# A change to a kernel

A Trainium2 kernel in raw Bass. Each change is traced through the code before it is run; then its result is given, and at the end why.

## The inputs

From the reference program:

~~~python
kernel_name = 'mk_xattn_ffn_d1_seqx_r4_11aa29'
~~~

The reference program's inputs, by name, type and shape:

~~~text
x: float32 [8, 512, 256]
ctx_2048: float32 [8, 512, 512]
mask_BxS2_fk1: float32 [8, 512]
L0_xattn_W_src: float32 [512, 512]
L0_xattn_b_src: float32 [512]
L0_xattn_W_tgt: float32 [256, 256]
L0_xattn_b_tgt: float32 [256]
L0_xattn_W_out: float32 [256, 512]
L0_xattn_b_out: float32 [256]
L0_ffn_gate_w: float32 [16, 256]
L0_ffn_w_gate: float32 [16, 256, 128]
L0_ffn_w_up: float32 [16, 256, 128]
L0_ffn_w_down: float32 [16, 128, 256]
L0_ffn_sw_gate: float32 [256, 128]
L0_ffn_sw_up: float32 [256, 128]
L0_ffn_sw_down: float32 [128, 256]
~~~

## The kernel

This version passes the check below. Parts that the changes do not touch are left out, as marked.

~~~python
from collections import Counter
from contextlib import ExitStack
import concourse.bass as bass
from concourse import mybir
F32 = mybir.dt.float32
F32R = mybir.dt.float32r
I32 = mybir.dt.int32
ALU = mybir.AluOpType
ACT = mybir.ActivationFunctionType
AX = mybir.AxisListType
B, S, D, F = 8, 512, 256, 512
HEADS, HD = 8, 32
E, H = 16, 128
NG = 2 * B
NU = 8 * NG
LN_EPS = 1e-5
# ... lines 17 to 23 stand in the diff
LAG = 2
NH = LAG + 1
N_LN1, N_LN2, N_GROWS, N_GATE = 24, 28, 18, 14
TODO = [(b, e) for b in range(B) for e in range(E + 1)]
def order():
    def chain(name, count, *key):
        return [(name, *key, i) for i in range(count)]
    out = []
    def run(c, k=None):
        k = len(c) if k is None else min(k, len(c))
        out.extend(c[:k])
        del c[:k]
    def pieces(g):
        if g >= NG:
            return []
        b, j = divmod(g, 2)
        own = [(0, [("q", g)]), (0.5, [("cut_q", g)]), (1.25, [("k", g)]),
               (1.5, [("cut_k", g), ("bias_row", g), ("stack", g, 0), ("stack", g, 1)] if g < 2 else
                [("cut_k", g), ("stack", g, 0), ("stack", g, 1)]),
               (3.5, [("stack", g, 2)]),
               (5.5, [("stack", g, 3)] if g < 2 else [("bias_row", g), ("stack", g, 3)]),
               (3, [("y", b, 0, j)]), (2, [("v", b, j)])]
        if j == 0:
            return [(0, [("mask_bias", b)]), *own]
        own.append((7.75, [("load_x", b + 2), ("load_mask", b + 2)] if b + 2 < B else []))
        if b + 1 < B:
            own += [((4.75, 5, 5.5, 6, 6.5, 7.5)[k], ahead(b + 1, k)) for k in range(6)]
        return own
    def ahead(b, part):
        if part >= 4:
            return [("turn_x", b, part - 4)]
# ... lines 55 to 60 stand in the diff
    run(ln, 8)
    out.append(("wt_hi",))
    out.extend(("ctx", 0, k) for k in range(4))
    out.append(("ws_hi",))
# ... lines 65 to 71 stand in the diff
    out += [("k", 0), ("cut_k", 0), ("bias_row", 0), *[("stack", 0, h) for h in range(4)]]
# ... lines 73 to 79 stand in the diff
        out.append(("scores", n))
    out += [("k", 1), ("cut_q", 1), ("cut_k", 1), ("load_mask", 2), ("bias_row", 1), ("stack", 1, 0), ("stack", 1, 1),
            *both_max(0, 3, range(4)), ("shift", 0, 1), ("stack", 1, 2), ("stack", 1, 3)]
    for k in range(6):
# ... lines 84 to 90 stand in the diff
        if g + 1 < NG:
            when = [(t, n // 2, n % 2) for n, t in enumerate((0, 0.5, 1, 1.5, 2.5, 3.5, 4.5, 5.5))]
            if g == 0:
                when = [(min(t + 1, 7), h, p) for t, h, p in when]
            for at, h, p in when:
                slots[at] += both_max(g + 1, h, (2 * p, 2 * p + 1))
            slots[2.5 if g else 3.5].append(("shift", g + 1, 0))
            slots[7.5].append(("shift", g + 1, 1))
        if g + 2 < NG:
# ... lines 100 to 109 stand in the diff
            slots[6].append(("early_w", 1))
            for n in range(3, 8):
                slots[n + 0.75] += norm[:7]
                del norm[:7]
        if g == NG - 1:
            slots[0].append(("early_w", 2))
            slots[1].append(("turn_x2", 0, 0))
            slots[2].append(("turn_x2", 0, 1))
            slots[3].append(("early_w", 3))
            slots[4].append(("early_w", 4))
            slots[5.75] += gating[:1]
# ... lines 121 to 143 stand in the diff
    def load_c(upto):
        nonlocal cb
        while cb < min(upto, B * E) and cb // E in turned:
            out.append(("load_c", cb))
# ... lines 148 to 188 left out
COUNT = {}
_seen = Counter()
for _step in ORDER:
# ... lines 192 to 199 stand in the diff
BANK_BEFORE = dict(zip(RING3[3:], RING3)) | dict(zip(RING2[2:], RING2))
class Waiter:
    def __init__(self, engine):
        self.engine, self.passed = engine, {}
    def wait_ge(self, sem, value):
        if self.passed.get(sem.name, 0) < value:
            self.passed[sem.name] = value
            self.engine.wait_ge(sem, value)
def hi3(ah, al, bh, bl):
    return [(ah, bh), (ah, bl), (al, bh)]
def f32(ap):
    return ap.bitcast(F32)
def build(nc, x, ctxT, mask, WsT, bs_k, bs_v, WtT, bt, WoT, bo, gate, wg, wu, wd, ident, out):
    cscr = nc.dram_tensor("combine_scratch", (B, E, S), F32, kind="Internal").ap()
    with ExitStack() as top:
        made = {}
        def sem(name):
            if name not in made:
                made[name] = top.enter_context(nc.semaphore(name))
            return made[name]
        P = [top.enter_context(nc.psum_tensor(f"ps{i}", [128, 512], F32)) for i in range(4)]
        STP = [top.enter_context(nc.psum_tensor(f"pst{i}", [128, 2, 512], F32)) for i in range(2)]
        GP = [P[0][:, :], P[1][:, :], STP[1][:, 0, :], STP[1][:, 1, :]]
        YP = STP[0]
        at_first_end = ORDER.index(("first_ends",))
        early_steps = set(ORDER[:at_first_end])
        def bank(step):
            return P[BANK[step] + (0 if step in early_steps else 2)][:, :]
# ... lines 228 to 230 left out
        ID = sb("ident_sb", [128, 128])
        X1 = sb("x1", [128, 4 * B, D])
# ... lines 233 to 236 left out
        s1 = maker(p1)
        early_at = -(-nc.sbuf_base // 32) * 32
        CR = s1("ctx_raw", [128, 4, S])
        CH, CL = s1("ctx_h", [128, 4, S], F32R), s1("ctx_l", [128, 4, S], F32R)
        WSh, WSl = s1("wsrc_h", [128, 4, 512], F32R), s1("wsrc_l", [128, 4, 512], F32R)
        WTh, WTl = s1("wtgt_h", [128, 2, D], F32R), s1("wtgt_l", [128, 2, D], F32R)
        FB = s1("f_buf", [128, 2, S])
        PH = {n: s1(f"{n}_h", [128, S], F32R) for n in "qk"}
        PL = {n: s1(f"{n}_l", [128, S], F32R) for n in "qk"}
# ... lines 246 to 273 stand in the diff
            size = 4
            for n in shape[1:]:
# ... lines 276 to 290 left out
        HHB, HLB = s2("hh", [128, NH, S], F32R), s2("hl", [128, NH, S], F32R)
# ... lines 292 to 294 left out
        DNh, DNl = (WX[:, :, 1024 + D * n:1024 + D * n + D] for n in range(2))
        def count(*step):
            return COUNT[step]
        def bank_free(step):
            s = BANK_BEFORE.get(step)
# ... lines 300 to 307 stand in the diff
                return sem("y_add"), COUNT[s]
            if kind == "max":
                return sem("max"), COUNT[s]
            if kind == "shift":
# ... lines 312 to 321 stand in the diff
                return sem("x2_lo"), COUNT[s]
            if kind == "gating":
                return sem("gating"), N_GATE * s[1] + 1
            if kind == "turn_c":
                return sem("ct"), COUNT[s]
            return sem("o_add"), COUNT[s]
        def stacked(g, h):
# ... lines 329 to 334 stand in the diff
            return sem(f"ld_mask{b % 2}"), 16 * (b // 2 + 1)
        def row_loaded(g):
            return sem(f"bias_row{g % 2}"), 16 * (g // 2 + 1)
# ... lines 338 to 345 left out
        SMALL = 16 * 5
# ... lines 347 to 352 left out
        def load_mask(e, b):
# ... lines 354 to 357 left out
        def rows(ap, n):
            return ap.rearrange("(a n) -> a n", a=1).to_broadcast([128, n])
        def sync_program(engine):
            sp = Waiter(engine)
# ... lines 362 to 367 left out
            for step in ORDER:
                kind = step[0]
                if kind == "first_loads":
                    load_x(engine, 0)
                    engine.dma_start(ID[:, :], ident).then_inc(sem("ld_ident"), 16)
                    engine.dma_start(ws_raw[0], WsT[0:256, :].rearrange("(k p) o -> p k o", p=128)).then_inc(
                        sem("ld_ws0"), 16)
# ... lines 375 to 381 stand in the diff
                    load_mask(engine, 1)
                    engine.dma_start(wo_raw, WoT.rearrange("(k p) o -> p k o", p=128)).then_inc(sem("ld_wo"), 16)
                elif kind == "load_x":
                    if step[1] == 2:
                        sp.wait_ge(sem("ln1"), LN1)
# ... lines 387 to 393 stand in the diff
                    sp.wait_ge(sem("ctx_lo"), 4 * b)
                    load_ctx(engine, b)
                elif kind == "bias_row":
                    g = step[1]
                    sp.wait_ge(sem("ones"), 3)
                    sp.wait_ge(sem("mask_bias"), g // 2 + 1)
# ... lines 400 to 403 left out
                elif kind == "stack":
                    _, g, h = step
                    z, r = g % 2, slice(32 * h, 32 * h + 32)
                    n = sem(f"stack{z}{h}")
                    sp.wait_ge(sem("q_lo"), g + 1)
                    sp.wait_ge(sem("k_lo"), g + 1)
# ... lines 410 to 415 left out
                elif kind == "shift":
                    _, g, a = step
                    sp.wait_ge(sem("nm"), COUNT[step])
# ... lines 419 to 423 left out
                    sp.wait_ge(sem("q_lo"), NG)
                    sp.wait_ge(sem("k_lo"), NG)
                    sp.wait_ge(sem("v_f"), 2 * B)
                    sp.wait_ge(sem("k"), NG)
                    sp.wait_ge(sem("y_add"), COUNT["y", B - 1, 0, 1])
                    sp.wait_ge(sem("x_bo"), B)
                    sp.wait_ge(sem("mask_bias"), B)
# ... lines 431 to 442 left out
                    sp.wait_ge(sem("ct"), b + 1)
# ... lines 444 to 460 left out
        def tensor_program(engine):
# ... lines 462 to 467 left out
            def turns(parts, done):
                for n, (dst, src) in enumerate(parts):
                    k = src.shape[0]
                    ins = engine.transpose(dst, src, ID[0:k, 0:k])
                ins.then_inc(done, 1)
            def own_bank(step):
                free = bank_free(step)
                if free is not None:
                    pe.wait_ge(*free)
                return bank(step)
            pe.wait_ge(sem("ld_ident"), 16)
            for step in ORDER:
# ... lines 480 to 482 left out
                    pe.wait_ge(sem("ln1"), LN1 * (b + 1))
# ... lines 484 to 490 left out
                    pe.wait_ge(sem("wt_lo"), 1)
# ... lines 492 to 499 left out
                    pe.wait_ge(sem("ws_lo"), 2)
# ... lines 501 to 506 left out
                    pe.wait_ge(sem("ws_lo"), 2)
# ... lines 508 to 520 left out
                        pe.wait_ge(sem("ut_lo"), 2 * (b + 1))
# ... lines 522 to 529 left out
                elif kind == "max":
                    _, g, h, q = step
# ... lines 532 to 534 left out
                    ps = own_bank(step)
                    engine.matmul(ps, QS[0:97, z, h, 128 * q:128 * q + 128], KS[0:97, z, h, :], start=True,
                                  stop=True).then_inc(sem("s_max"), 1)
                elif kind == "shift":
                    _, g, a = step
                    pe.wait_ge(sem("max"), COUNT["max", g, 2 * a + 1, 3])
                    ps = own_bank(step)
                    turns([(ps[0:2, 128 * q:128 * q + 128], MX[:, g % 2, q, 2 * a:2 * a + 2]) for q in range(4)],
                          sem("mx_t"))
                elif kind == "scores":
# ... lines 545 to 551 left out
                    if n >= 2:
                        pe.wait_ge(sem("exp"), n - 1)
                    for i in range(2):
                        ins = engine.matmul(STP[n % 2][:, i, :], KS[0:98, z, 2 * a + i, 128 * k:128 * k + 128],
# ... lines 556 to 583 stand in the diff
                    turns([(gb[:, k, :], GW[:, 128 * k:128 * k + 128]) for k in range(2)], sem("gate_t"))
                elif kind == "turn_x2":
                    _, b, j = step
                    pe.wait_ge(sem("ln2"), LN2 * (b + 1) - 3)
                    ps = own_bank(step)
                    turns([(ps[:, 128 * q:128 * q + 128], XM[:, q, 128 * j:128 * j + 128]) for q in range(4)], sem("x2_t"))
                elif kind == "gating" and step[2] == 0:
# ... lines 591 to 594 left out
                    for q in range(4):
                        tok = slice(128 * q, 128 * q + 128)
                        ins = mms(lp[:, q, :], [y for k in range(2) for y in
                                                hi3(X2h[:, b % 2, k, tok], X2l[:, b % 2, k, tok], GTh[:, k, :], GTl[:, k, :])])
                    ins.then_inc(sem("logit"), 1)
                elif kind == "turn_c":
                    b = step[1]
                    pe.wait_ge(sem("gating"), N_GATE * (b + 1))
# ... lines 603 to 612 stand in the diff
                    b, e = TODO[n]
                    z = b % 2
# ... lines 615 to 622 left out
                elif kind == "down":
# ... lines 624 to 629 left out
                    for j in range(2):
                        o = slice(128 * j, 128 * j + 128)
                        ins = mms(YP[:, j, :], hi3(DNh[:, e, o], DNl[:, e, o], HHB[:, w, :], HLB[:, w, :]),
                                  start=e == 0, stop=e == E)
                    ins.then_inc(sem("dn"), 1)
                elif kind == "store":
                    _, b, half = step
# ... lines 637 to 640 left out
        def scalar_program(engine):
            act = Waiter(engine)
            def copy(dst, src, func=ACT.Copy, **kw):
                return engine.activation(dst, src, func, **kw)
            for step in ORDER:
# ... lines 646 to 652 left out
                elif kind == "ctx":
                    _, b, k = step
# ... lines 655 to 664 left out
                    act.wait_ge(sem("ld_wo"), 16)
                    copy(WOh[:, :, :], wo_raw).then_inc(sem("wo_hi"), 1)
                elif kind == "turn_x":
                    _, b, j = step
                    act.wait_ge(sem("x_t"), 2 * b + j + 1)
                    if b > 0:
                        act.wait_ge(sem("y"), COUNT["y", b - 1, 0, 1])
                        act.wait_ge(sem("q"), 2 * b)
                    copy(XTh[:, j, :], bank(step)).then_inc(sem("xt_hi"), 1)
                elif kind == "cut_q":
                    g = step[1]
                    act.wait_ge(sem("q_f"), g + 1)
# ... lines 677 to 690 stand in the diff
                        prev = [s for s in ORDER if s[0] == "shift"][COUNT[step] - 2]
                        act.wait_ge(*nm_loaded(prev[1], prev[2]))
                    copy(NM[:, :], bank(step)[0:2, :], scale=-1.0).then_inc(sem("nm"), 1)
                elif kind == "scores":
# ... lines 695 to 718 stand in the diff
                        act.wait_ge(*bank_free(step))
                    copy(bank(step)[0:E, 0:D], GW[:, :], ACT.Square, accum_out=GN[:, :]).then_inc(sem("gate_sq"), 1)
                elif step == ("grows", N_GROWS - 1):
                    act.wait_ge(sem("gate_t"), 1)
                    gb = bank(step)[:, 0:2 * E].rearrange("p (k e) -> p k e", k=2)
                    copy(GTh[:, :, :], gb).then_inc(sem("gate_hi"), 1)
                elif kind == "second_starts":
                    act.wait_ge(sem("ctx_lo"), 4 * B)
                    act.wait_ge(sem("q_lo"), NG)
                    act.wait_ge(sem("k_lo"), NG)
                    act.wait_ge(sem("v_f"), 2 * B)
                    act.wait_ge(sem("k"), NG)
                    act.wait_ge(sem("y_add"), COUNT["y", B - 1, 0, 1])
                    act.wait_ge(sem("x_bo"), B)
# ... lines 733 to 740 left out
                elif kind == "turn_x2":
                    _, b, j = step
# ... lines 743 to 746 left out
                elif kind == "gating" and step[2] == 0:
                    b = step[1]
                    act.wait_ge(sem("gating"), N_GATE * b + 1)
                    copy(SC[:, :, :], LG[:, :, :], ACT.Tanh, scale=0.5).then_inc(sem("tanh"), 1)
                elif kind == "turn_c":
                    b = step[1]
                    act.wait_ge(sem("c_t"), b + 1)
                    if b > 0:
# ... lines 755 to 765 stand in the diff
                    if n >= 2:
                        act.wait_ge(sem("hq"), n - 1)
                    copy(SG[:, n % 2, :], GP[2 * n % 4], ACT.Silu).then_inc(sem("silu"), 1)
# ... lines 769 to 783 left out
        def rsqrt(dve, done, at, tag, v, y, i):
            a, b = small[tag, "a"][:, :], small[tag, "b"][:, :]
            dve.wait_ge(done, at)
            if i == 0:
                ins = dve.engine.tensor_scalar(a.bitcast(I32), v.bitcast(I32), 1, None, ALU.arith_shift_right)
            elif i == 1:
                ins = dve.engine.tensor_scalar(y.bitcast(I32), a.bitcast(I32), -1, RSQRT_SEED, ALU.mult, ALU.add)
            elif i % 3 == 2:
                ins = dve.engine.scalar_tensor_tensor(out=a, in0=y, scalar=-0.5, in1=y, op0=ALU.mult, op1=ALU.mult)
            elif i % 3 == 0:
                ins = dve.engine.tensor_tensor(b, a, v, ALU.mult)
# ... lines 795 to 797 left out
        def vector_program(engine):
            dve = Waiter(engine)
            for step in ORDER:
# ... lines 801 to 803 left out
                    at, done = LN1 * b + i, sem("ln1")
# ... lines 805 to 826 left out
                    engine.tensor_tensor(WTl[:, :, :], wt_raw, f32(WTh[:, :, :]), ALU.subtract).then_inc(sem("wt_lo"), 1)
# ... lines 828 to 832 left out
                            sem("ws_lo"), 1)
                elif kind == "mask_bias":
# ... lines 835 to 838 left out
                    engine.tensor_scalar(MR[:, b % 2, :], MB[96:97, b % 2, :], 0.0, MASKED, ALU.is_equal,
                                         ALU.mult).then_inc(sem("mask_bias"), 1)
                elif kind == "turn_x":
                    _, b, j = step
# ... lines 843 to 877 stand in the diff
                    dve.wait_ge(sem("y"), COUNT[step])
                    if part == 0:
                        dve.wait_ge(sem("x_bo"), b + 1)
                    else:
                        dve.wait_ge(sem("y_add"), COUNT["y", b, 0, half])
                    engine.tensor_tensor(xs, bank(step).rearrange("p (n d) -> p n d", n=2), xs, ALU.add).then_inc(
                        sem("y_add"), 1)
                elif kind == "max":
                    _, g, h, q = step
                    dve.wait_ge(sem("s_max"), COUNT[step])
# ... lines 888 to 911 stand in the diff
                        dve.wait_ge(sem("gate_sq"), 1)
                        engine.tensor_scalar(GN[:, :], GN[:, :], 1e-30, None, ALU.max).then_inc(done, 1)
# ... lines 914 to 927 left out
                    dve.wait_ge(sem("q_lo"), NG)
                    dve.wait_ge(sem("x_bo"), B)
# ... lines 930 to 978 left out
                elif kind == "gating":
                    _, b, i = step
                    done, base = sem("gating"), N_GATE * b
# ... lines 982 to 1000 left out
                    elif i == 11:
                        dve.wait_ge(done, base + 11)
                        engine.reciprocal(TS8[:, :, :], TS8[:, :, :]).then_inc(done, 1)
                    elif i == 12:
                        engine.tensor_tensor(SC[:, :, :], SC[:, :, :], REP[:, :, :], ALU.subtract).then_inc(done, 1)
                    elif i == 13:
                        dve.wait_ge(done, base + 13)
# ... lines 1008 to 1016 stand in the diff
                    b, e = TODO[n]
                    w = n % 2
# ... lines 1019 to 1031 left out
                elif kind == "store":
                    _, b, half = step
# ... lines 1034 to 1040 left out
        def gpsimd_program(engine):
            pool = Waiter(engine)
            for step in ORDER:
                kind = step[0]
                if kind == "ones":
                    engine.memset(f32(QS[96:98, :, :, :]), 1.0).then_inc(sem("ones"), 1)
# ... lines 1047 to 1064 stand in the diff
                    engine.tensor_tensor(WOl[:, :, :], wo_raw, f32(WOh[:, :, :]), ALU.subtract).then_inc(sem("wo_lo"), 1)
# ... lines 1066 to 1078 stand in the diff
                    gl = GUl[:, e].rearrange("p a k h -> p (a k) h")
                    pool.wait_ge(sem("w_hi"), 2 * i + 1)
                    engine.tensor_tensor(gl, WR[:, e % NR, 0:4, :], f32(gh), ALU.subtract).then_inc(sem("w_lo"), 1)
                    pool.wait_ge(sem("w_hi"), 2 * i + 2)
                    engine.tensor_tensor(DNl[:, e, :], WR[:, e % NR, 4:6, :].rearrange("p a b -> p (a b)"),
                                         f32(DNh[:, e, :]), ALU.subtract).then_inc(sem("w_lo"), 1)
# ... lines 1085 to 1091 left out
def kernel(x, ctx_2048, mask_BxS2_fk1, L0_xattn_W_src, L0_xattn_b_src, L0_xattn_W_tgt, L0_xattn_b_tgt,
# ... lines 1093 to 1099 left out
    ins = {
        "x": c(a(x).reshape(B * S, D)),
        "ctxT": c(a(ctx_2048).reshape(B * S, F).T),
# ... lines 1103 to 1109 stand in the diff
        "bo": c(a(L0_xattn_b_out)),
        "gate": c(a(L0_ffn_gate_w)),
# ... lines 1112 to 1123 left out
~~~

## The check

Each version is built for the chip and then run in the instruction-level simulator with its race detector on. The run must end, and the outputs must be finite and agree with the reference within bounds. A version can fail by a data race, a semaphore race, a deadlock, NaN or inf, wrong values, a read of memory that it has not written, or a refusal by the build. The simulator fills memory that was never written with NaN and refuses most reads of bytes that still belong to an earlier tile.

## Change 1, to the kernel above

~~~diff
--- before.py
+++ after.py
@@ -17,7 +17,8 @@
 L2_EPS = 1e-12
 MASKED = -1e30
 RSQRT_SEED = 0x5F3759DF
-NB = 4
+NB = 6
+SLOTS = (0, 1, 2, 3, 4, 5, 0, 1, 4, 5, 2, 3, 0, 1, 4, 5)
 NR = 3
 NC = 4
 NEARLY = 5
@@ -55,6 +56,8 @@
         return [("ctx", b, part)] + ([("load_ctx", b + 1)] if part == 3 and b + 1 < B else [])
     def both_max(g, h, qs):
         return [("max", g, h, q) for q in qs]
+    def ln1_of(b):
+        return chain("ln1", N_LN1, b) + [("x_bo", b)]
     out.append(("first_loads",))
     out.append(("ones",))
     ln = chain("ln1", N_LN1, 0)
@@ -65,7 +68,7 @@
     run(ln)
     out += [("load_x", 2), ("load_ctx", 1), ("wt_lo",), ("mask_bias", 0), ("turn_x", 0, 0), ("turn_x", 0, 1),
             ("ws_lo",), ("wo",)]
-    ln = chain("ln1", N_LN1, 1)
+    ln = ln1_of(1)
     run(ln, 6)
     out += [("q", 0), ("cut_q", 0)]
     run(ln, 10)
@@ -73,7 +76,7 @@
     for half in range(2):
         out.append(("v", 0, half))
         run(ln, 6)
-    out += [*both_max(0, 0, range(4)), ("y", 0, 0, 0), *both_max(0, 1, range(4)), ("y", 0, 0, 1), ("shift", 0, 0)]
+    out += [("bo",), ("x_bo", 0), *both_max(0, 0, range(4)), ("y", 0, 0, 0), *both_max(0, 1, range(4)), ("y", 0, 0, 1), ("shift", 0, 0)]
     run(ln)
     out += [*both_max(0, 2, range(4)), ("q", 1)]
     for n in range(2):
@@ -84,7 +87,6 @@
         out += ahead(1, k)
     grows = chain("grows", N_GROWS)
     norm, gating = chain("ln2", N_LN2, 0), chain("gating", N_GATE, 0)
-    late = []
     for g in range(NG):
         b, j = divmod(g, 2)
         slots = {n / 4: [] for n in range(32)}
@@ -100,10 +102,17 @@
             for at, p in pieces(g + 2):
                 slots[min(at + 2, 7.25) if g == 0 and at < 7.25 else at] += p
         if g > 0:
-            slots[5].append(("turn_u", (g - 1) // 2, (g - 1) % 2))
+            slots[0.5].append(("turn_s", g - 1))
+            slots[1.75] += [("turn_r", g - 1), ("cut_u", g - 1)]
+        slots[0.25].append(("e_add", g, 0, 0))
+        slots[1.25].append(("e_add", g, 0, 1))
+        slots[3.75].append(("e_add", g, 1, 0))
+        slots[5.25].append(("e_add", g, 1, 1))
+        slots[4.75].append(("attend", g, 0))
+        slots[7.25].append(("attend", g, 1))
         if j == 0 and b > 0:
-            slots[6].append(("y", b - 1, 1, 0))
-            slots[7].append(("y", b - 1, 1, 1))
+            slots[5].append(("y", b - 1, 1, 0))
+            slots[6].append(("y", b - 1, 1, 1))
         if g == NG - 2:
             slots[2.25].append(("second_starts",))
             slots[4].append(("early_w", 0))
@@ -121,23 +130,17 @@
             slots[6] += gating[1:6]
             slots[6.75] += gating[6:11]
             slots[7.5] += gating[11:]
-        c = grows if g == 1 else chain("ln1", N_LN1, b + 2) if j == 0 and b + 2 < B else []
+        c = grows if g == 1 else ln1_of(b + 2) if j == 0 and b + 2 < B else []
         for s in range(8):
             n = 8 * g + s
             out.extend(slots[s])
             if n + 2 < NU:
                 out.append(("scores", n + 2))
-            out.extend(slots[s + 0.25] + slots[s + 0.5])
-            out.append(("attend", n))
-            if late:
-                out.append(late.pop(0))
-            if n % 4 == 3:
-                late.append(("finish", n))
-            out.extend(slots[s + 0.75])
+            out.extend(slots[s + 0.25] + slots[s + 0.5] + slots[s + 0.75])
             run(c, 4)
         run(c)
-    out += late
-    out += [("turn_u", B - 1, 1), ("turn_c", 0), ("y", B - 1, 1, 0), ("y", B - 1, 1, 1), ("first_ends",)]
+    out += [("turn_s", NG - 1), ("turn_c", 0), ("turn_r", NG - 1), ("cut_u", NG - 1), ("y", B - 1, 1, 0),
+            ("y", B - 1, 1, 1), ("first_ends",)]
     cb, split = 0, NEARLY
     turned = {0}
     tail = []
@@ -192,8 +195,8 @@
     _seen[_step[0]] += 1
     COUNT[_step] = _seen[_step[0]]
 RING3 = [s for s in ORDER[:ORDER.index(("first_ends",))]
-         if s[0] in ("q", "k", "v", "y", "max", "shift", "turn_x", "turn_u", "finish", "turn_x2", "turn_c")
-         or s in (("gating", 0, 0), ("grows", 0), ("grows", N_GROWS - 1))]
+         if s[0] in ("q", "k", "v", "y", "max", "shift", "turn_x", "turn_s", "turn_r", "turn_x2", "turn_c", "bo")
+         or s[0] == "attend" and s[2] == 1 or s in (("gating", 0, 0), ("grows", 0), ("grows", N_GROWS - 1))]
 RING2 = [s for s in ORDER[ORDER.index(("first_ends",)):]
          if s[0] in ("turn_x2", "turn_c", "store") or (s[0] == "gating" and s[2] == 0)]
 BANK = {s: i % 3 for i, s in enumerate(RING3)} | {s: i % 2 for i, s in enumerate(RING2)}
@@ -246,28 +249,28 @@
         XTh, XTl = s1("xt_h", [128, 2, S], F32R), s1("xt_l", [128, 2, S], F32R)
         XN = s1("xn", [128, 4, D])
         MB = s1("mask_rows", [128, 2, S])
-        BV, BO = s1("bv_rows", [128, D]), s1("bo_rows", [128, D])
+        BVB, BO = s1("bv_cols", [128, 2, 128]), s1("bo_rows", [128, D])
         late_at = nc.sbuf_base
         WOh, WOl = s1("wout_h", [128, 4, D], F32R), s1("wout_l", [128, 4, D], F32R)
         QS, KS = s1("q_stack", [128, 2, 4, S], F32R), s1("k_stack", [128, 2, 4, S], F32R)
-        VB = s1("v_buf", [128, 2, 4, HEADS, 64])
+        VB = s1("v_buf", [128, 2, 4, HEADS, HD])
         EB = s1("e_buf", [128, NB, 2, S])
-        UB = s1("u_buf", [128, 4, D])
-        BK, BT = s1("bk", [128, 2]), s1("bt", [128, 2])
-        OS = s1("o_sb", [128, 2, S])
-        MR = s1("mask_bias_rows", [97, 2, S], F32R)[96:97, :, :]
+        ES = s1("e_sums", [128, 2, 2, S])
+        UB, OS, SS = s1("u_buf", [128, S]), s1("o_sb", [128, S]), s1("sum_sb", [128, S])
+        ON = s1("ones_sb", [128, 128])
+        BK, BT, BV = s1("bk", [128, 2]), s1("bt", [128, 2]), s1("bv", [128, 2])
+        shift_rows = s1("shift_rows", [97, 2, S], F32R)
+        MR, NM = shift_rows[96:97, :, :], shift_rows[0:2, 0, :]
         MX = s1("mx", [128, 2, 4, 4])
-        NM = s1("nm", [2, S], F32R)
         ST1, MV1, RS1 = s1("st1", [128, 4, 6]), s1("mv1", [128, 4, 2]), s1("rs1", [128, 4])
         VE1 = s1("ve1", [128, 4])
-        RU = s1("ru", [128, 4, 2, 1])
+        RU = s1("ru", [128, 4, 4, 1])
         GW = s1("gate_sb", [E, D])
         GN, GR = s1("gate_n", [E, 1]), s1("gate_r", [E, 1])
         UTh, UTl = s1("ut_h", [128, 2, S], F32R), s1("ut_l", [128, 2, S], F32R)
         wt_raw = EB[:, 0, :, :].rearrange("p a b -> p (a b)")[:, 0:512].rearrange("p (k o) -> p k o", k=2)
         wo_raw = EB[:, 1, :, :].rearrange("p a b -> p (a b)").rearrange("p (k o) -> p k o", k=4)
-        ws_raw = [FB[:, :, :].rearrange("p a b -> p (a b)").rearrange("p (k o) -> p k o", k=2),
-                  UB[:, :, :].rearrange("p t d -> p (t d)").rearrange("p (k o) -> p k o", k=2)]
+        ws_raw = [EB[:, n, :, :].rearrange("p a b -> p (a b)").rearrange("p (k o) -> p k o", k=2) for n in (2, 3)]
         place = [early_at]
         def s2(name, shape, dt=F32):
             t = nc.alloc_sbuf_tensor_at(name, shape, dt, offset=place[0])
@@ -300,8 +303,12 @@
             if s is None:
                 return None
             kind = s[0]
-            if kind in ("q", "k"):
-                return sem(f"{kind}_f"), COUNT[s]
+            if kind == "q":
+                return sem("q_f"), COUNT[s]
+            if kind == "k":
+                return sem("k_lo"), COUNT[s]
+            if kind == "bo":
+                return sem("bo"), 1
             if kind == "v":
                 return sem("v_f"), COUNT[s]
             if kind == "y":
@@ -312,10 +319,12 @@
                 return sem("nm"), COUNT[s]
             if kind == "turn_x":
                 return sem("xt_lo"), COUNT[s]
-            if kind == "turn_u":
-                return sem("ut_lo"), COUNT[s]
-            if kind == "finish":
-                return sem("o_norm"), 2 * COUNT[s]
+            if kind == "attend":
+                return sem("s_sb"), s[1] + 1
+            if kind == "turn_s":
+                return sem("recip"), COUNT[s]
+            if kind == "turn_r":
+                return sem("u_norm"), COUNT[s]
             if kind == "grows":
                 return (sem("gate_sq"), 1) if s[1] == 0 else (sem("gate_lo"), 1)
             if kind == "turn_x2":
@@ -329,6 +338,8 @@
             return sem(f"stack{g % 2}{h}"), 96 * (g // 2 + 1)
         def scores_done(g, h):
             return sem("s_t"), COUNT["scores", 8 * g + 4 * (h // 2) + 3]
+        def burst_done(g, part):
+            return sem("av"), 2 * g + part + 1
         def x_loaded(b):
             return sem(f"ld_x{b % 2}"), 16 * (b // 2 + 1)
         def mask_loaded(b):
@@ -375,7 +386,7 @@
                     engine.dma_start(ws_raw[1], WsT[256:512, :].rearrange("(k p) o -> p k o", p=128)).then_inc(
                         sem("ld_ws1"), 16)
                     load_mask(engine, 0)
-                    for dst, src in ((BT, bt), (BK, bs_k), (BV, rows(bs_v, D)), (BO, rows(bo, D)),
+                    for dst, src in ((BT, bt), (BK, bs_k), (BV, bs_v), (BO, rows(bo, D)),
                                      (GW, gate)):
                         engine.dma_start(dst[:, :], src).then_inc(sem("ld_small"), 16)
                     load_x(engine, 1)
@@ -387,7 +398,8 @@
                     load_x(engine, step[1])
                 elif kind == "load_mask":
                     b = step[1]
-                    sp.wait_ge(sem("k_f"), count("k", 2 * b - 3))
+                    sp.wait_ge(sem("q_f"), count("q", 2 * b - 3))
+                    sp.wait_ge(sem("mask_bias"), b - 1)
                     load_mask(engine, b)
                 elif kind == "load_ctx":
                     b = step[1]
@@ -556,28 +568,45 @@
                                             QS[0:98, z, 2 * a + i, :], start=True, stop=True)
                     ins.then_inc(sem("s_t"), 1)
                 elif kind == "attend":
-                    n = step[1]
-                    g, a, k = n // 8, n // 4 % 2, n % 4
-                    b, hh = g // 2, 4 * (g % 2) + 2 * a
+                    _, g, part = step
+                    b, hh = g // 2, 4 * (g % 2)
                     pe.wait_ge(sem("v_f"), 2 * (b + 1))
-                    pe.wait_ge(sem("exp"), n + 1)
-                    if k == 0 and n >= 4:
-                        pe.wait_ge(sem("o_sb"), n // 4)
-                    for i in range(2):
-                        ins = engine.matmul(P[3][64 * i:64 * i + 64, :], VB[:, b % 2, k, hh + i, :],
-                                            EB[:, n % NB, i, :], start=k == 0, stop=k == 3)
+                    if part == 0 and g > 0:
+                        pe.wait_ge(sem("o_sb"), g)
+                    for k in (0, 1) if part == 0 else (2, 3):
+                        pe.wait_ge(sem("exp"), 8 * g + 4 + k + 1)
+                        for i in range(4):
+                            ins = engine.matmul(P[3][32 * i:32 * i + 32, :], VB[:, b % 2, k, hh + i, :],
+                                                EB[:, SLOTS[(8 * g + 4 * (i // 2) + k) % 16], i % 2, :],
+                                                start=k == 0, stop=k == 3)
+                    if part == 1:
+                        ps = own_bank(step)
+                        for i in range(4):
+                            engine.matmul(ps[32 * i:32 * i + 32, :], ON[:, 0:32],
+                                          EB[:, SLOTS[(8 * g + 4 * (i // 2) + 3) % 16], i % 2, :],
+                                          start=True, stop=False)
+                        pe.wait_ge(sem("e_add"), COUNT["e_add", g, 1, 1])
+                        for i in range(4):
+                            ins = engine.matmul(ps[32 * i:32 * i + 32, :], ON[:, 0:32], ES[:, i // 2, i % 2, :],
+                                                start=False, stop=True)
                     ins.then_inc(sem("av"), 1)
-                elif kind == "finish":
-                    i = step[1] // 4
-                    pe.wait_ge(sem("o_sb"), i + 1)
+                elif kind == "turn_s":
+                    g = step[1]
+                    pe.wait_ge(sem("s_sb"), g + 1)
                     ps = own_bank(step)
-                    turns([(ps[:, 128 * q:128 * q + 128], OS[:, i % 2, 128 * q:128 * q + 128]) for q in range(4)],
-                          sem("o_t"))
-                elif kind == "turn_u":
-                    _, b, j = step
-                    pe.wait_ge(sem("o_norm"), 2 * 2 * (2 * b + j + 1))
+                    turns([(ps[:, 128 * q:128 * q + 128], SS[:, 128 * q:128 * q + 128]) for q in range(4)], sem("s_turned"))
+                elif kind == "turn_r":
+                    g = step[1]
+                    pe.wait_ge(sem("spread"), g + 1)
                     ps = own_bank(step)
-                    turns([(ps[:, 128 * q:128 * q + 128], UB[:, q, 128 * j:128 * j + 128]) for q in range(4)], sem("u_t"))
+                    turns([(ps[:, 128 * q:128 * q + 128], SS[:, 128 * q:128 * q + 128]) for q in range(4)], sem("r_turned"))
+                elif kind == "bo":
+                    pe.wait_ge(sem("ld_wo"), 16)
+                    pe.wait_ge(sem("bv_cols"), 2)
+                    ps = own_bank(step)
+                    for k in range(2):
+                        ins = engine.matmul(ps[:, 0:D], BVB[:, k, :], wo_raw[:, 2 + k, :], start=k == 0, stop=k == 1)
+                    ins.then_inc(sem("bo_t"), 1)
                 elif kind == "grows" and step[1] == N_GROWS - 1:
                     pe.wait_ge(sem("gate_n"), N_GROWS - 4)
                     gb = own_bank(step)[:, 0:2 * E].rearrange("p (k e) -> p k e", k=2)
@@ -603,10 +632,10 @@
                     ps = own_bank(step)
                     turns([(ps[0:E, 128 * q:128 * q + 128], LG[:, q, :]) for q in range(4)], sem("c_t"))
                 elif kind == "first_ends":
-                    for s in RING3[-3:]:
-                        pe.wait_ge(*{"y": (sem("y_add"), COUNT["y", B - 1, 1, 1]), "turn_c": (sem("ct"), 1),
-                                     "turn_u": (sem("ut_lo"), 2 * B)}[s[0]])
-                    pe.wait_ge(sem("o_sb"), NU // 4)
+                    pe.wait_ge(sem("y_add"), COUNT["y", B - 1, 1, 1])
+                    pe.wait_ge(sem("ct"), 1)
+                    pe.wait_ge(sem("u_norm"), NG)
+                    pe.wait_ge(sem("o_sb"), NG)
                     pe.wait_ge(sem("exp"), NU)
                 elif kind == "gate_up":
                     n = step[1]
@@ -677,14 +706,22 @@
                     if g > 0:
                         for h in range(4):
                             act.wait_ge(*stacked(g - 1, h))
-                    copy(PH["q"][:, :], FB[:, 0, :]).then_inc(sem("q_hi"), 1)
+                    copy(PH["q"][:, :], FB[:, g % 2, :]).then_inc(sem("q_hi"), 1)
                 elif kind == "cut_k":
                     g = step[1]
-                    act.wait_ge(sem("k_f"), g + 1)
+                    act.wait_ge(sem("k"), g + 1)
+                    act.wait_ge(sem("ld_small"), SMALL)
                     if g > 0:
                         for h in range(4):
                             act.wait_ge(*stacked(g - 1, h))
-                    copy(PH["k"][:, :], FB[:, 1, :]).then_inc(sem("k_hi"), 1)
+                    copy(PH["k"][:, :], bank(("k", g)), ACT.Identity, bias=BK[:, g % 2:g % 2 + 1]).then_inc(sem("k_hi"), 1)
+                elif kind == "v":
+                    _, b, half = step
+                    act.wait_ge(sem("v"), COUNT[step])
+                    if b >= 2:
+                        act.wait_ge(*burst_done(2 * b - 3, 1))
+                    copy(VB[:, b % 2, 2 * half:2 * half + 2, :, :].rearrange("p n h d -> p (n h d)"), bank(step)).then_inc(
+                        sem("v_f"), 1)
                 elif kind == "shift":
                     act.wait_ge(sem("mx_t"), COUNT[step])
                     if COUNT[step] > 1:
@@ -695,24 +732,34 @@
                     n = step[1]
                     act.wait_ge(sem("s_t"), n + 1)
                     if n < NB:
+                        act.wait_ge(sem("wt_lo"), 1)
+                        act.wait_ge(sem("ws_lo"), 2)
                         act.wait_ge(sem("wo_lo"), 1)
+                        act.wait_ge(sem("bo_t"), 1)
                     else:
-                        act.wait_ge(sem("av"), n - NB + 1)
-                    copy(EB[:, n % NB, :, :], STP[n % 2][:, :, :], ACT.Exp, scale=HD ** -0.5).then_inc(sem("exp"), 1)
-                elif kind == "attend":
-                    n = step[1]
-                    if n % 4 == 3:
-                        i = n // 4
-                        act.wait_ge(sem("av"), n + 1)
-                        if i >= 2:
-                            act.wait_ge(sem("o_t"), i - 1)
-                        copy(OS[:, i % 2, :], P[3][:, :]).then_inc(sem("o_sb"), 1)
-                elif kind == "turn_u":
-                    _, b, j = step
-                    act.wait_ge(sem("u_t"), 2 * b + j + 1)
-                    if b > 0:
-                        act.wait_ge(sem("y"), COUNT["y", b - 1, 1, 1])
-                    copy(UTh[:, j, :], bank(step)).then_inc(sem("ut_hi"), 1)
+                        m = max(m for m in range(n) if SLOTS[m % 16] == SLOTS[n % 16])
+                        act.wait_ge(*burst_done(m // 8, m % 4 // 2))
+                        if m % 4 < 3:
+                            act.wait_ge(sem("e_add"), COUNT["e_add", m // 8, m // 4 % 2, m % 4 // 2])
+                    copy(EB[:, SLOTS[n % 16], :, :], STP[n % 2][:, :, :], ACT.Exp, scale=HD ** -0.5).then_inc(sem("exp"), 1)
+                elif kind == "attend" and step[2] == 1:
+                    g = step[1]
+                    act.wait_ge(*burst_done(g, 1))
+                    if g > 0:
+                        act.wait_ge(sem("u_norm"), g)
+                    copy(SS[:, :], bank(step)).then_inc(sem("s_sb"), 1)
+                    copy(OS[:, :], P[3][:, :]).then_inc(sem("o_sb"), 1)
+                elif kind == "turn_s":
+                    g = step[1]
+                    act.wait_ge(sem("recip"), g + 1)
+                    copy(SS[:, :].rearrange("p (q h d) -> p q h d", q=4, h=4),
+                         RU[:, :, :, :].to_broadcast([128, 4, 4, HD])).then_inc(sem("spread"), 1)
+                elif kind == "cut_u":
+                    g = step[1]
+                    act.wait_ge(sem("u_norm"), g + 1)
+                    if g >= 2:
+                        act.wait_ge(sem("y"), COUNT["y", g // 2 - 1, 1, 1])
+                    copy(UTh[:, g % 2, :], UB[:, :]).then_inc(sem("ut_hi"), 1)
                 elif step == ("grows", 0):
                     act.wait_ge(sem("ld_small"), SMALL)
                     if bank_free(step) is not None:
@@ -755,11 +802,10 @@
                         act.wait_ge(sem("st_ct"), 16 * b)
                     copy(CT[:, :], bank(step)[0:E, :]).then_inc(sem("ct"), 1)
                 elif kind == "first_ends":
-                    act.wait_ge(sem("av"), NU)
-                    act.wait_ge(sem("o_norm"), NU // 2)
+                    act.wait_ge(sem("av"), 2 * NG)
+                    act.wait_ge(sem("u_norm"), NG)
                     act.wait_ge(sem("y_add"), COUNT["y", B - 1, 1, 1])
-                    act.wait_ge(sem("u_t"), 2 * B)
-                    act.wait_ge(sem("o_t"), NU // 4)
+                    act.wait_ge(sem("ut_lo"), NG)
                 elif kind == "gate_up":
                     n = step[1]
                     act.wait_ge(sem("gu"), 2 * n + 1)
@@ -843,35 +889,30 @@
                     dve.wait_ge(sem("xt_hi"), 2 * b + j + 1)
                     engine.tensor_tensor(XTl[:, j, :], bank(step), f32(XTh[:, j, :]), ALU.subtract).then_inc(
                         sem("xt_lo"), 1)
-                elif kind in ("q", "k"):
+                elif kind == "q":
                     g = step[1]
                     b, j = divmod(g, 2)
-                    fb, bias = (0, BT) if kind == "q" else (1, BK)
-                    dve.wait_ge(sem(kind), g + 1)
+                    dve.wait_ge(sem("q"), g + 1)
                     dve.wait_ge(*mask_loaded(b))
                     dve.wait_ge(sem("ld_small"), SMALL)
-                    if kind == "q":
-                        dve.wait_ge(*((sem("ws_lo"), 2) if g == 0 else (sem("q_lo"), g)))
-                    else:
-                        dve.wait_ge(*((sem("ws_lo"), 2) if g == 0 else (sem("k_lo"), g)))
-                    engine.scalar_tensor_tensor(out=FB[:, fb, :], in0=bank(step), scalar=bias[:, j:j + 1],
-                                                in1=MB[:, b % 2, :], op0=ALU.add, op1=ALU.mult).then_inc(sem(f"{kind}_f"), 1)
+                    if g >= 2:
+                        dve.wait_ge(sem("q_lo"), g - 1)
+                    engine.scalar_tensor_tensor(out=FB[:, g % 2, :], in0=bank(step), scalar=BT[:, j:j + 1],
+                                                in1=MB[:, b % 2, :], op0=ALU.add, op1=ALU.mult).then_inc(sem("q_f"), 1)
                 elif kind == "cut_k":
                     g = step[1]
                     dve.wait_ge(sem("k_hi"), g + 1)
-                    engine.tensor_tensor(PL["k"][:, :], FB[:, 1, :], f32(PH["k"][:, :]), ALU.subtract).then_inc(
-                        sem("k_lo"), 1)
-                elif kind == "v":
-                    _, b, half = step
-                    dve.wait_ge(sem("v"), COUNT[step])
-                    dve.wait_ge(sem("ld_small"), SMALL)
-                    dve.wait_ge(sem("ones"), 3)
-                    if b >= 2:
-                        dve.wait_ge(sem("av"), 16 * (b - 1))
-                    bv = BV[:, :].rearrange("p (a h d) -> p a h d", a=1, h=HEADS).to_broadcast([128, 2, HEADS, HD])
-                    engine.tensor_tensor(VB[:, b % 2, 2 * half:2 * half + 2, :, 0:HD],
-                                         bank(step).rearrange("p (n h d) -> p n h d", n=2, h=HEADS), bv,
-                                         ALU.add).then_inc(sem("v_f"), 1)
+                    engine.scalar_tensor_tensor(out=PL["k"][:, :], in0=bank(("k", g)), scalar=BK[:, g % 2:g % 2 + 1],
+                                                in1=f32(PH["k"][:, :]), op0=ALU.add, op1=ALU.subtract).then_inc(
+                                                    sem("k_lo"), 1)
+                elif kind == "bo":
+                    for k in range(2):
+                        dve.wait_ge(sem("ld_small"), SMALL)
+                        dve.wait_ge(sem("ones"), 3)
+                        engine.tensor_scalar(BVB[:, k, :], ON[:, :], BV[:, k:k + 1], None, ALU.mult).then_inc(
+                            sem("bv_cols"), 1)
+                    dve.wait_ge(sem("bo_t"), 1)
+                    engine.tensor_tensor(BO[:, :], bank(step)[:, 0:D], BO[:, :], ALU.add).then_inc(sem("bo"), 1)
                 elif kind == "y":
                     _, b, part, half = step
                     xs = X1[:, 4 * b + 2 * half:4 * b + 2 * half + 2, :]
@@ -888,24 +929,20 @@
                     if g >= 2:
                         dve.wait_ge(sem("mx_t"), COUNT["shift", g - 2, h // 2])
                     engine.tensor_reduce(MX[:, g % 2, q, h:h + 1], bank(step), AX.X, ALU.max).then_inc(sem("max"), 1)
-                elif kind == "finish":
-                    i = step[1] // 4
-                    g, a = i // 2, i % 2
-                    o = bank(step).rearrange("p (q h c) -> p q h c", q=4, h=2)
-                    at = 128 * (g % 2) + 64 * a
-                    dst = UB[:, :, at:at + 64].rearrange("p q (h d) -> p q h d", h=2)
-                    dve.wait_ge(sem("o_t"), i + 1)
-                    engine.reciprocal(RU[:, :, :, :], o[:, :, :, HD:HD + 1]).then_inc(sem("o_norm"), 1)
-                    dve.wait_ge(sem("o_norm"), 2 * i + 1)
-                    if g >= 2:
-                        dve.wait_ge(sem("u_t"), g - 1)
-                    engine.tensor_tensor(dst, o[:, :, :, 0:HD], RU[:, :, :, :].to_broadcast([128, 4, 2, HD]),
-                                         ALU.mult).then_inc(sem("o_norm"), 1)
-                elif kind == "turn_u":
-                    _, b, j = step
-                    dve.wait_ge(sem("ut_hi"), 2 * b + j + 1)
-                    engine.tensor_tensor(UTl[:, j, :], bank(step), f32(UTh[:, j, :]), ALU.subtract).then_inc(
-                        sem("ut_lo"), 1)
+                elif kind == "turn_s":
+                    g = step[1]
+                    dve.wait_ge(sem("s_turned"), g + 1)
+                    if g > 0:
+                        dve.wait_ge(sem("spread"), g)
+                    engine.reciprocal(RU[:, :, :, :], bank(step).rearrange("p (q h d) -> p q h d", q=4, h=4)[:, :, :, 0:1]
+                                      ).then_inc(sem("recip"), 1)
+                elif kind == "turn_r":
+                    g = step[1]
+                    dve.wait_ge(sem("r_turned"), g + 1)
+                    dve.wait_ge(sem("o_sb"), g + 1)
+                    if g > 0:
+                        dve.wait_ge(sem("ut_lo"), g)
+                    engine.tensor_tensor(UB[:, :], bank(step), OS[:, :], ALU.mult).then_inc(sem("u_norm"), 1)
                 elif kind == "grows":
                     i, done = step[1], sem("gate_n")
                     if i == 1:
@@ -1008,9 +1045,8 @@
                         engine.tensor_tensor(LG[:, :, :], SC[:, :, :], TS8[:, :, :].to_broadcast([128, 4, E]),
                                              ALU.mult).then_inc(done, 1)
                 elif kind == "first_ends":
-                    dve.wait_ge(sem("av"), NU)
-                    dve.wait_ge(sem("o_t"), NU // 4)
-                    dve.wait_ge(sem("u_t"), 2 * B)
+                    dve.wait_ge(sem("av"), 2 * NG)
+                    dve.wait_ge(sem("ut_lo"), NG)
                     dve.wait_ge(sem("y"), COUNT["y", B - 1, 1, 1])
                 elif kind == "gate_up":
                     n = step[1]
@@ -1047,18 +1083,18 @@
                     pool.wait_ge(sem("ones"), 1)
                     engine.memset(f32(KS[96:98, :, :, :]), 1.0).then_inc(sem("ones"), 1)
                     pool.wait_ge(sem("ones"), 2)
-                    engine.memset(VB[:, :, :, :, HD:64], 1.0).then_inc(sem("ones"), 1)
+                    engine.memset(ON[:, :], 1.0).then_inc(sem("ones"), 1)
                 elif kind == "ctx":
                     _, b, k = step
                     pool.wait_ge(sem("ctx_hi"), 4 * b + k + 1)
                     engine.tensor_tensor(CL[:, k, :], CR[:, k, :], f32(CH[:, k, :]), ALU.subtract).then_inc(
                         sem("ctx_lo"), 1)
-                elif kind == "ln1" and step[2] == N_LN1 - 1:
+                elif kind == "x_bo":
                     b = step[1]
                     xs = X1[:, 4 * b:4 * b + 4, :]
                     bo4 = BO[:, :].rearrange("p (a d) -> p a d", a=1).to_broadcast([128, 4, D])
                     pool.wait_ge(sem("ln1"), LN1 * (b + 1))
-                    pool.wait_ge(sem("ld_small"), SMALL)
+                    pool.wait_ge(sem("bo"), 1)
                     engine.tensor_tensor(xs, xs, bo4, ALU.add).then_inc(sem("x_bo"), 1)
                 elif kind == "wo":
                     pool.wait_ge(sem("wo_hi"), 1)
@@ -1066,13 +1102,31 @@
                 elif kind == "cut_q":
                     g = step[1]
                     pool.wait_ge(sem("q_hi"), g + 1)
-                    engine.tensor_tensor(PL["q"][:, :], FB[:, 0, :], f32(PH["q"][:, :]), ALU.subtract).then_inc(
+                    engine.tensor_tensor(PL["q"][:, :], FB[:, g % 2, :], f32(PH["q"][:, :]), ALU.subtract).then_inc(
                         sem("q_lo"), 1)
+                elif kind == "e_add":
+                    _, g, a, i = step
+                    n = 8 * g + 4 * a
+                    pool.wait_ge(sem("exp"), n + 2 + i)
+                    if i == 0:
+                        if g > 0:
+                            pool.wait_ge(*burst_done(g - 1, 1))
+                        first = EB[:, SLOTS[n % 16], :, :]
+                    else:
+                        pool.wait_ge(sem("e_add"), COUNT["e_add", g, a, 0])
+                        first = ES[:, a, :, :]
+                    engine.tensor_tensor(ES[:, a, :, :], first, EB[:, SLOTS[(n + 1 + i) % 16], :, :], ALU.add).then_inc(
+                        sem("e_add"), 1)
+                elif kind == "cut_u":
+                    g = step[1]
+                    pool.wait_ge(sem("ut_hi"), g + 1)
+                    engine.tensor_tensor(UTl[:, g % 2, :], UB[:, :], f32(UTh[:, g % 2, :]), ALU.subtract).then_inc(
+                        sem("ut_lo"), 1)
                 elif kind == "first_ends":
-                    pool.wait_ge(sem("av"), NU)
-                    pool.wait_ge(sem("u_t"), 2 * B)
+                    pool.wait_ge(sem("av"), 2 * NG)
+                    pool.wait_ge(sem("u_norm"), NG)
                     pool.wait_ge(sem("y"), COUNT["y", B - 1, 1, 1])
-                    pool.wait_ge(sem("ut_lo"), 2 * B)
+                    pool.wait_ge(sem("ut_hi"), NG)
                 elif kind == "split_w":
                     e, i = step[1], W_AT[step[1]] - 1
                     gh = GUh[:, e].rearrange("p a k h -> p (a k) h")
@@ -1103,7 +1157,7 @@
         "mask": c(a(mask_BxS2_fk1)),
         "WsT": c(a(L0_xattn_W_src).T),
         "bs_k": c(a(L0_xattn_b_src)[0:D].reshape(2, 128).T),
-        "bs_v": c(a(L0_xattn_b_src)[D:2 * D]),
+        "bs_v": c(a(L0_xattn_b_src)[D:2 * D].reshape(2, 128).T),
         "WtT": c(a(L0_xattn_W_tgt).T),
         "bt": c(a(L0_xattn_b_tgt).reshape(2, 128).T),
         "WoT": c(a(L0_xattn_W_out).T),
~~~

### Trace

1. Hunks in order.
- NB goes 4→6 and SLOTS maps units to EB slots. `ln1_of` adds `x_bo` steps, and a `bo` step is added.
- The slot table gains `turn_s`, `turn_r`, `cut_u`, `e_add` and two `attend` bursts per g. `finish`, `turn_u` and `late` go. RING3 membership changes.
- Buffers: VB is halved, ES/SS/ON/BVB are added, UB/OS shrink, NM shares the tensor `shift_rows` with MR, and ws_raw moves to EB slots 2 and 3.
- `bank_free`: k is now freed by `k_lo` instead of `k_f`, and attend, turn_s, turn_r and bo get entries.
- SP: the BV shape and the mask reload waits change.
- PE: attend bursts into P[3], sums into a ring bank, new turns, the bo matmul, first_ends waits.
- ACT: `cut_k` reads the k bank, v is copied, exp waits change, the SS copies are new, and the OS and UTh copies change.
- DVE: the k step disappears, `cut_k` reads the bank, and bo, reciprocal and u_norm are added.
- Pool: ON memset, x_bo, e_add and cut_u. Host: bs_v is reshaped.

2. Space. Growth in bytes per partition: EB +8192, VB -8192, ES +8192, UB and OS -4096 together, SS +2048, ON +512, NM -2048, RU +32, BV +8, about +4650. The printed buffers add up as ID and X1 33280, CR to WSl 40960, WT 4096, FB 4096, PH/PL 8192, XT 8192, XN and MB 8192, BVB and BO 2048, WO 8192, QS/KS 32768, VB 8192, EB 24576, ES 8192, UB/OS/SS 6144, ON 512, shift rows 4096, GW 1024, UT 8192 and about 540 of small ones. That is near 211490. The Trainium skill's SBUF page gives about 208 KiB usable, 212992. Roughly 1500 bytes remain for unprinted small tiles. This stays a modest risk, with no excess shown.

3. Do EB slots collide? Units 0..7 use slots 0,1,2,3,4,5,0,1. Unit 6 overwrites slot 0, so m=0, and it waits `burst_done(0, 0)` and e_add (0,0,0). Part 0 reads units 0,1,4,5, which covers slot 0. Unit 8 takes slot 4, m=4, burst (0,0). Unit 10 takes slot 2, m=2, burst (0,1). Unit 16 takes slot 0, m=12, burst (1,0). Units with m%4==3 are summed only by PE, inside the part 1 burst. The reuse waits hold. The first six units cover wt_raw, wo_raw and ws_raw through `wt_lo`, `ws_lo`, `wo_lo` and `bo_t`.

4. Can exp of unit 8g+6 block the burst it waits for? It is emitted at s=4 and attend(g,0) at 4.75. PE needs `exp >= 8g+6` there, that is units up to 8g+5, emitted at s=3. No cycle arises from that pair by itself.

5. ES, SS, OS, UB. ES is rewritten at i==0 after `burst_done(g - 1, 1)`. SS is rewritten by ACT after `recip` (the PE read is over) and again after `u_norm`. UB is rewritten after `ut_lo >= g`. UTh waits for y of the earlier batch. All are ordered.

6. The bo path. BVB[p,k,:] = bv, and the matmul gives sum over p of bv·wo_raw[:,2+k], added to BO before x_bo. Softmax weights sum to one, so the algebra is sound provided part 1 of y uses those rows; its lines are left out. Sums use 32-row column tiles, one per quadrant of a bank, so the `start=True` clears stay apart under the PSUM page's quadrant rule.

7. Now the k bank. Before, DVE's k step moved the bank to FB, so it was free at the k step itself. Now `if kind == "k": return sem("k_lo"), COUNT[s]`, and k_lo is raised at DVE's `cut_k`, a later step of ORDER. Question: can three ring steps fit between k and its cut_k?

8. Middle of ordinary g (g>0): k at 1.25; slots[1.5] holds two `max` steps and then cut_k, because `when` is appended before `pieces`. Only two ring steps lie between. The third, turn_r at 1.75, comes after cut_k. That spacing is safe.

9. g=0 is shifted. `slots[min(at + 2, 7.25) ...] += p` puts k(2) at 3.25 and cut_k(2) at 3.5. `when` becomes t+1, so n=4 (2.5) lands at 3.5: max(1,2,0), max(1,2,1). Then `slots[2.5 if g else 3.5].append(("shift", g + 1, 0))` appends shift(1,0) to slots[3.5], still before the pieces loop. With `slots[s + 0.25] + slots[s + 0.5]`, the emission for s=3 after scores(5) is: k(2), max(1,2,0), max(1,2,1), shift(1,0), cut_k(2). The e_add at 3.75 comes later and is not in the ring, and `run(c, 4)` comes only after the slots.

10. RING3 holds k, max, max, shift consecutively, so BANK_BEFORE[shift(1,0)] = k(2). COUNT of k(2) is 3, so PE at shift(1,0) executes `pe.wait_ge(k_lo, 3)` through `own_bank` before its transposes.

11. Who raises k_lo to 3? DVE at cut_k(2), after `dve.wait_ge(sem("k_hi"), g + 1)`, that is 3. k_hi's third increment is ACT's copy at cut_k(2). ACT walks the same ORDER and meets shift(1,0) first: `act.wait_ge(sem("mx_t"), COUNT[step])`, with COUNT = 3 (shifts (0,0), (0,1), (1,0)). mx_t's third increment is on PE's transposes in shift(1,0), behind the k_lo wait. The cycle is PE waits DVE, DVE waits ACT, ACT waits PE. No other instruction increments k_lo or mx_t in the printed code, and the earlier cut_k(0) and cut_k(1) give only 2.

12. Does anything get there first? The preamble's k(0) and cut_k(0) are adjacent. k(1) is followed by cut_q(1) and cut_k(1) with no ring step between. Exp units 0 to 5 need nothing beyond step 3. So execution reaches this point on every schedule.

13. Weighing: the SBUF total is close but not shown to exceed the limit, and the new buffers' orderings hold. The wait cycle at shift(1,0) is certain from the printed lines. The forecast is a deadlock in the first pass of the g loop.

Verdict before the run: it deadlocks (chance of passing: 3 in 100).

### Result

The version failed with a data race.

~~~text
RaceCondition: Single-core race (core 0)
READ(x1) without proper synchronization with prior op WRITE(x1) which is Pool instruction #16, but this READ is only synchronized with Pool instructions through #15.
Prior Instruction I-12214 :  PL TensorTensor out=[dt.float32@x1_set:[[8192, 128], [1, 1024]]] in=[dt.float32@x1_set:[[8192, 128], [1, 1024]], dt.float32@bo_rows_set:[[256, 128], [0, 4], [1, 256]]] op=AluOpType.add  update:S[x_bo]++1
Current Instruction I-9228 : DVE TensorTensor wait:S[x_bo]>=1 out=[dt.float32@x1_set:[[8192, 128], [1, 512]]] in=[dt.float32@ps2_set:[[512, 128], [1, 512]], dt.float32@x1_set:[[8192, 128], [1, 512]]] op=AluOpType.add  update:S[y_add]++1
~~~

## Trying a fix

The DVE read is `y` (0, 0, 0), which accepts `x_bo>=1`. The unordered prior op is Pool's add of `bo_rows` into `x1`. `ln = ln1_of(1)` holds 24 `ln1` steps and `("x_bo", 1)`; the runs of 6, 10, 6 and 6 allow 28 steps, so that step enters ORDER before `("bo",), ("x_bo", 0)`. Pool adds batch 1 first, and its increment satisfies the wait meant for batch 0. Pool #15 against #16 fits these neighbouring adds. The repair must emit `x_bo` in batch order; raising the count would only hide the swap. Later batches are in order. The cycle of trace steps 9 to 11 also remains: `shift` (1, 0) waits on `k_lo` before `cut_k` (2). It must follow that cut, so it moves from 3.5 to 4.

~~~diff
--- before.py
+++ after.py
@@ -69,5 +69,5 @@
     out += [("load_x", 2), ("load_ctx", 1), ("wt_lo",), ("mask_bias", 0), ("turn_x", 0, 0), ("turn_x", 0, 1),
             ("ws_lo",), ("wo",)]
-    ln = ln1_of(1)
+    ln = chain("ln1", N_LN1, 1)
     run(ln, 6)
     out += [("q", 0), ("cut_q", 0)]
@@ -79,5 +79,5 @@
     out += [("bo",), ("x_bo", 0), *both_max(0, 0, range(4)), ("y", 0, 0, 0), *both_max(0, 1, range(4)), ("y", 0, 0, 1), ("shift", 0, 0)]
     run(ln)
-    out += [*both_max(0, 2, range(4)), ("q", 1)]
+    out += [("x_bo", 1), *both_max(0, 2, range(4)), ("q", 1)]
     for n in range(2):
         out.append(("scores", n))
@@ -97,5 +97,5 @@
             for at, h, p in when:
                 slots[at] += both_max(g + 1, h, (2 * p, 2 * p + 1))
-            slots[2.5 if g else 3.5].append(("shift", g + 1, 0))
+            slots[2.5 if g else 4].append(("shift", g + 1, 0))
             slots[7.5].append(("shift", g + 1, 1))
         if g + 2 < NG:
~~~

Batch 0 now gives the first `x_bo` increment, and batch 1 the second, before `y` (1, 0, 0). `shift` (1, 0) still takes the bank of `k` (2), but `cut_k` (2) precedes it on ACT and DVE, and it still comes before `scores` 8 at slot 6. No buffer grows. The risk lies in orderings of the new attention and second-half buffers that the early stop hid, and in left-out waits; a pass is somewhat more likely than not. Chance of passing: 66 in 100.

The patched version passed the check.

The pass bears out the two order changes together: neither was run alone, no run showed the deadlock, and the patched version was not run on a chip. The patch cures the swap. It gives up a little earliness of batch 1's add and of `shift` (1, 0). "Raising the count would only hide the swap" is false: `x_bo` at 2 would order the read after both adds, so emitting `x_bo` in batch order is one repair and not the only one. "It must follow that cut" holds only while `shift` takes `k` (2)'s bank.

## Why change 1 failed

The rule, seen in the code and the message, is that a count on one engine's compute increments, as Pool's adds here, names the first of them, not a batch. Here it bears on the wait at `b + 1`, which is right only while the adds run in batch order. Before the change Pool did the add at `kind == "ln1" and step[2] == N_LN1 - 1`, the end of each batch's own chain.

The second rule is that a bank's next user must not wait for a release that itself waits, directly or through earlier waits on other engines, for that user. A release that merely stands later in ORDER does no harm; here ACT must pass its `mx_t` wait of `shift` (1, 0) before it reaches `cut_k` (2). Before the change `k_f`, raised at the `k` step itself, released the bank.

A chip would be at risk too: the engines run independently, and both read and rewrite the same X1 rows, so an addition can be lost (not run).

The trace in hindsight. No step visited the order of the `x_bo` steps. Step 5 closed "All are ordered" over ES, SS, OS, UB and UTh only, and step 6 checked the algebra of `bo` without asking which batch's add increments `x_bo` first. It was tacitly assumed that increments come in batch order.

Step 12, "execution reaches this point on every schedule", was false for this check: the race is met earlier, in the preamble's `y` for batch 0.

Steps 7 to 11 hold on recount as a second fault, which no run showed by itself. The patched version does not have it: `shift` (1, 0) at slot 4 comes after `cut_k` (2).

To carry over. When a step that increments a counted semaphore is moved, check that its increments still occur in the order that waits such as `b + 1` assume, or that each wait's count covers the increment it needs; where the step goes into a list dealt out in portions, count the portions.
